# One-hot matmul lookup of four small embedding tables in the prologue of the first half, in place of their row gathers

A Trainium2 kernel in raw Bass, reviewed for correctness before it was run.

## The reference

~~~python
import numpy as np
import jax
import jax.numpy as jnp
def _softmax(x, axis=-1):
    return jax.nn.softmax(x, axis=axis)
def _gelu(x):
    return jax.nn.gelu(x, approximate=True)
def _silu(x):
    return jax.nn.silu(x)
def _sigmoid(x):
    return jax.nn.sigmoid(x)
def _layernorm(x, axis=-1, eps=1e-05):
    m = jnp.mean(x, axis=axis, keepdims=True)
    v = jnp.var(x, axis=axis, keepdims=True)
    return (x - m) / jnp.sqrt(v + eps)
def _scatter_add(tgt, idx, src, axis=0):
    return tgt.at[idx].add(src)
def _segment_sum(src, seg, n):
    return jax.ops.segment_sum(src, seg, n)
kernel_name = 'mk_dlrm_tower_d1_rec_r8_42a78f'
def setup_inputs(seed: int=0):
    np.random.seed(seed)
    _w = jnp.asarray
    def _rec_inputs():
        import jax
        import jax.numpy as jnp
        _tk = jax.random.key(seed)
        dense_ctx = jax.random.normal(jax.random.fold_in(_tk, 190), (2048, 16), jnp.float32)
        ids = jnp.stack([jax.random.randint(jax.random.fold_in(_tk, 200 + f), (2048,), 0, v, jnp.int32) for f, v in enumerate([125000, 12500, 1000, 12500, 12500, 1000, 12500, 12500, 1250, 12500, 1000, 1000, 1250, 1250, 12500, 12500, 1250, 12500, 12500, 125000, 1250, 1250, 12500, 1000, 12500, 12500, 1000, 1000, 1250, 1250, 1000, 1000, 1000, 12500, 1000, 1250, 1000, 1250, 1000, 1000])], axis=1)
        tbl_0 = 0.05 * jax.random.normal(jax.random.fold_in(_tk, 500 + 0), (125000, 64), jnp.float32)
        tbl_1 = 0.05 * jax.random.normal(jax.random.fold_in(_tk, 500 + 1), (12500, 64), jnp.float32)
        tbl_2 = 0.05 * jax.random.normal(jax.random.fold_in(_tk, 500 + 2), (1000, 64), jnp.float32)
        tbl_3 = 0.05 * jax.random.normal(jax.random.fold_in(_tk, 500 + 3), (12500, 64), jnp.float32)
        tbl_4 = 0.05 * jax.random.normal(jax.random.fold_in(_tk, 500 + 4), (12500, 64), jnp.float32)
        tbl_5 = 0.05 * jax.random.normal(jax.random.fold_in(_tk, 500 + 5), (1000, 64), jnp.float32)
        tbl_6 = 0.05 * jax.random.normal(jax.random.fold_in(_tk, 500 + 6), (12500, 64), jnp.float32)
        tbl_7 = 0.05 * jax.random.normal(jax.random.fold_in(_tk, 500 + 7), (12500, 64), jnp.float32)
        tbl_8 = 0.05 * jax.random.normal(jax.random.fold_in(_tk, 500 + 8), (1250, 64), jnp.float32)
        tbl_9 = 0.05 * jax.random.normal(jax.random.fold_in(_tk, 500 + 9), (12500, 64), jnp.float32)
        tbl_10 = 0.05 * jax.random.normal(jax.random.fold_in(_tk, 500 + 10), (1000, 64), jnp.float32)
        tbl_11 = 0.05 * jax.random.normal(jax.random.fold_in(_tk, 500 + 11), (1000, 64), jnp.float32)
        tbl_12 = 0.05 * jax.random.normal(jax.random.fold_in(_tk, 500 + 12), (1250, 64), jnp.float32)
        tbl_13 = 0.05 * jax.random.normal(jax.random.fold_in(_tk, 500 + 13), (1250, 64), jnp.float32)
        tbl_14 = 0.05 * jax.random.normal(jax.random.fold_in(_tk, 500 + 14), (12500, 64), jnp.float32)
        tbl_15 = 0.05 * jax.random.normal(jax.random.fold_in(_tk, 500 + 15), (12500, 64), jnp.float32)
        tbl_16 = 0.05 * jax.random.normal(jax.random.fold_in(_tk, 500 + 16), (1250, 64), jnp.float32)
        tbl_17 = 0.05 * jax.random.normal(jax.random.fold_in(_tk, 500 + 17), (12500, 64), jnp.float32)
        tbl_18 = 0.05 * jax.random.normal(jax.random.fold_in(_tk, 500 + 18), (12500, 64), jnp.float32)
        tbl_19 = 0.05 * jax.random.normal(jax.random.fold_in(_tk, 500 + 19), (125000, 64), jnp.float32)
        tbl_20 = 0.05 * jax.random.normal(jax.random.fold_in(_tk, 500 + 20), (1250, 64), jnp.float32)
        tbl_21 = 0.05 * jax.random.normal(jax.random.fold_in(_tk, 500 + 21), (1250, 64), jnp.float32)
        tbl_22 = 0.05 * jax.random.normal(jax.random.fold_in(_tk, 500 + 22), (12500, 64), jnp.float32)
        tbl_23 = 0.05 * jax.random.normal(jax.random.fold_in(_tk, 500 + 23), (1000, 64), jnp.float32)
        tbl_24 = 0.05 * jax.random.normal(jax.random.fold_in(_tk, 500 + 24), (12500, 64), jnp.float32)
        tbl_25 = 0.05 * jax.random.normal(jax.random.fold_in(_tk, 500 + 25), (12500, 64), jnp.float32)
        tbl_26 = 0.05 * jax.random.normal(jax.random.fold_in(_tk, 500 + 26), (1000, 64), jnp.float32)
        tbl_27 = 0.05 * jax.random.normal(jax.random.fold_in(_tk, 500 + 27), (1000, 64), jnp.float32)
        tbl_28 = 0.05 * jax.random.normal(jax.random.fold_in(_tk, 500 + 28), (1250, 64), jnp.float32)
        tbl_29 = 0.05 * jax.random.normal(jax.random.fold_in(_tk, 500 + 29), (1250, 64), jnp.float32)
        tbl_30 = 0.05 * jax.random.normal(jax.random.fold_in(_tk, 500 + 30), (1000, 64), jnp.float32)
        tbl_31 = 0.05 * jax.random.normal(jax.random.fold_in(_tk, 500 + 31), (1000, 64), jnp.float32)
        tbl_32 = 0.05 * jax.random.normal(jax.random.fold_in(_tk, 500 + 32), (1000, 64), jnp.float32)
        tbl_33 = 0.05 * jax.random.normal(jax.random.fold_in(_tk, 500 + 33), (12500, 64), jnp.float32)
        tbl_34 = 0.05 * jax.random.normal(jax.random.fold_in(_tk, 500 + 34), (1000, 64), jnp.float32)
        tbl_35 = 0.05 * jax.random.normal(jax.random.fold_in(_tk, 500 + 35), (1250, 64), jnp.float32)
        tbl_36 = 0.05 * jax.random.normal(jax.random.fold_in(_tk, 500 + 36), (1000, 64), jnp.float32)
        tbl_37 = 0.05 * jax.random.normal(jax.random.fold_in(_tk, 500 + 37), (1250, 64), jnp.float32)
        tbl_38 = 0.05 * jax.random.normal(jax.random.fold_in(_tk, 500 + 38), (1000, 64), jnp.float32)
        tbl_39 = 0.05 * jax.random.normal(jax.random.fold_in(_tk, 500 + 39), (1000, 64), jnp.float32)
        _rk = jax.random.fold_in(_tk, 7)
        W_top1 = 0.0354441 * jax.random.normal(jax.random.fold_in(_tk, 801), (796, 512), jnp.float32)
        W_top2 = 0.0441942 * jax.random.normal(jax.random.fold_in(_tk, 802), (512, 256), jnp.float32)
        W_top3 = 0.0625 * jax.random.normal(jax.random.fold_in(_tk, 803), (256, 1), jnp.float32)
        b_top1 = jnp.zeros((512,), jnp.float32)
        b_top2 = jnp.zeros((256,), jnp.float32)
        return (dense_ctx, ids, tbl_0, tbl_1, tbl_2, tbl_3, tbl_4, tbl_5, tbl_6, tbl_7, tbl_8, tbl_9, tbl_10, tbl_11, tbl_12, tbl_13, tbl_14, tbl_15, tbl_16, tbl_17, tbl_18, tbl_19, tbl_20, tbl_21, tbl_22, tbl_23, tbl_24, tbl_25, tbl_26, tbl_27, tbl_28, tbl_29, tbl_30, tbl_31, tbl_32, tbl_33, tbl_34, tbl_35, tbl_36, tbl_37, tbl_38, tbl_39, W_top1, b_top1, W_top2, b_top2, W_top3)
    dense_ctx, ids, tbl_0, tbl_1, tbl_2, tbl_3, tbl_4, tbl_5, tbl_6, tbl_7, tbl_8, tbl_9, tbl_10, tbl_11, tbl_12, tbl_13, tbl_14, tbl_15, tbl_16, tbl_17, tbl_18, tbl_19, tbl_20, tbl_21, tbl_22, tbl_23, tbl_24, tbl_25, tbl_26, tbl_27, tbl_28, tbl_29, tbl_30, tbl_31, tbl_32, tbl_33, tbl_34, tbl_35, tbl_36, tbl_37, tbl_38, tbl_39, W_top1, b_top1, W_top2, b_top2, W_top3 = _rec_inputs()
    def _L0_rec_setup():
        import jax, jax.numpy as jnp
        import numpy as np
        B, N, E = (1024, 40, 64)
        P = N * (N - 1) // 2
        def _pair_indices(n):
            row, col = ([], [])
            for i in range(n - 1):
                for j in range(i + 1, n):
                    row.append(i)
                    col.append(j)
            return (np.asarray(row), np.asarray(col))
        key = jax.random.key(seed)
        k1, k2 = jax.random.split(key)
        inputs = jax.random.normal(k1, (B, N, E), dtype=jnp.float32)
        std = float(np.sqrt(2.0 / (E + E)))
        param = jax.random.normal(k2, (E, P, E), dtype=jnp.float32) * std
        return {'inputs': inputs, 'param': param}
    _L0_rec_all = _L0_rec_setup()
    _L0_rec_in = {k: v for k, v in _L0_rec_all.items() if k in ('param',)}
    del _L0_rec_all
    return {'dense_ctx': dense_ctx, 'ids': ids, 'tbl_0': tbl_0, 'tbl_1': tbl_1, 'tbl_2': tbl_2, 'tbl_3': tbl_3, 'tbl_4': tbl_4, 'tbl_5': tbl_5, 'tbl_6': tbl_6, 'tbl_7': tbl_7, 'tbl_8': tbl_8, 'tbl_9': tbl_9, 'tbl_10': tbl_10, 'tbl_11': tbl_11, 'tbl_12': tbl_12, 'tbl_13': tbl_13, 'tbl_14': tbl_14, 'tbl_15': tbl_15, 'tbl_16': tbl_16, 'tbl_17': tbl_17, 'tbl_18': tbl_18, 'tbl_19': tbl_19, 'tbl_20': tbl_20, 'tbl_21': tbl_21, 'tbl_22': tbl_22, 'tbl_23': tbl_23, 'tbl_24': tbl_24, 'tbl_25': tbl_25, 'tbl_26': tbl_26, 'tbl_27': tbl_27, 'tbl_28': tbl_28, 'tbl_29': tbl_29, 'tbl_30': tbl_30, 'tbl_31': tbl_31, 'tbl_32': tbl_32, 'tbl_33': tbl_33, 'tbl_34': tbl_34, 'tbl_35': tbl_35, 'tbl_36': tbl_36, 'tbl_37': tbl_37, 'tbl_38': tbl_38, 'tbl_39': tbl_39, 'W_top1': W_top1, 'b_top1': b_top1, 'W_top2': W_top2, 'b_top2': b_top2, 'W_top3': W_top3, 'L0_rec_param': _L0_rec_in['param']}
def reference(dense_ctx, ids, tbl_0, tbl_1, tbl_2, tbl_3, tbl_4, tbl_5, tbl_6, tbl_7, tbl_8, tbl_9, tbl_10, tbl_11, tbl_12, tbl_13, tbl_14, tbl_15, tbl_16, tbl_17, tbl_18, tbl_19, tbl_20, tbl_21, tbl_22, tbl_23, tbl_24, tbl_25, tbl_26, tbl_27, tbl_28, tbl_29, tbl_30, tbl_31, tbl_32, tbl_33, tbl_34, tbl_35, tbl_36, tbl_37, tbl_38, tbl_39, W_top1, b_top1, W_top2, b_top2, W_top3, L0_rec_param):
    import jax
    import jax.numpy as jnp
    def _L0_rec_ref(inputs, param):
        import jax, jax.numpy as jnp
        import numpy as np
        B, N, E = (1024, 40, 64)
        P = N * (N - 1) // 2
        def _pair_indices(n):
            row, col = ([], [])
            for i in range(n - 1):
                for j in range(i + 1, n):
                    row.append(i)
                    col.append(j)
            return (np.asarray(row), np.asarray(col))
        n = inputs.shape[1]
        rowidx, colidx = _pair_indices(n)
        p = inputs[:, rowidx]
        q = inputs[:, colidx]
        out = jnp.einsum('bie,fie,bif->bi', p, param, q)
        return out[:, None, :]
    e = jnp.stack([tbl_0[ids[:, 0]], tbl_1[ids[:, 1]], tbl_2[ids[:, 2]], tbl_3[ids[:, 3]], tbl_4[ids[:, 4]], tbl_5[ids[:, 5]], tbl_6[ids[:, 6]], tbl_7[ids[:, 7]], tbl_8[ids[:, 8]], tbl_9[ids[:, 9]], tbl_10[ids[:, 10]], tbl_11[ids[:, 11]], tbl_12[ids[:, 12]], tbl_13[ids[:, 13]], tbl_14[ids[:, 14]], tbl_15[ids[:, 15]], tbl_16[ids[:, 16]], tbl_17[ids[:, 17]], tbl_18[ids[:, 18]], tbl_19[ids[:, 19]], tbl_20[ids[:, 20]], tbl_21[ids[:, 21]], tbl_22[ids[:, 22]], tbl_23[ids[:, 23]], tbl_24[ids[:, 24]], tbl_25[ids[:, 25]], tbl_26[ids[:, 26]], tbl_27[ids[:, 27]], tbl_28[ids[:, 28]], tbl_29[ids[:, 29]], tbl_30[ids[:, 30]], tbl_31[ids[:, 31]], tbl_32[ids[:, 32]], tbl_33[ids[:, 33]], tbl_34[ids[:, 34]], tbl_35[ids[:, 35]], tbl_36[ids[:, 36]], tbl_37[ids[:, 37]], tbl_38[ids[:, 38]], tbl_39[ids[:, 39]]], axis=1)
    z = _L0_rec_ref(e, L0_rec_param)
    z = z.reshape(z.shape[0], -1)
    h = jnp.concatenate([z, dense_ctx], axis=1)
    h = jnp.maximum(h @ W_top1 + b_top1, 0.0)
    h = jnp.maximum(h @ W_top2 + b_top2, 0.0)
    y = h @ W_top3
    return y
_drawn_inputs = setup_inputs
def setup_inputs(seed=0):
    import zlib
    import numpy as np
    out = dict(_drawn_inputs(seed))
    spreads = {'b_top1': (0.0, 0.1), 'b_top2': (0.0, 0.1)}
    factors = {}
    for name, (base, spread) in spreads.items():
        noise = np.random.default_rng([zlib.crc32(name.encode()), seed]).standard_normal(out[name].shape)
        drawn = base * np.exp(spread * noise) if base else spread * noise
        out[name] = jnp.asarray(drawn.astype(out[name].dtype))
    for name, factor in factors.items():
        out[name] = (out[name] * factor).astype(out[name].dtype)
    return out
~~~

## The kernel before

This version passed the check below.

~~~python
from contextlib import ExitStack
import concourse.bass as bass
from concourse import mybir
F32 = mybir.dt.float32
F32R = mybir.dt.float32r
I32 = mybir.dt.int32
ALU = mybir.AluOpType
ACT = mybir.ActivationFunctionType
P = 128
FIELDS, E = 40, 64
HALVES = 2
COUPLES = FIELDS // 2
STEPS = COUPLES
CHUNK = 512
QRING, STAGES, WRING, PRING = 6, 7, 4, 3
GATHER_LEAD = STAGES - 1
SUM_LAG = 2
W_LEAD = 3
TOWER_GATHERS = 4
POOL_SPLITS = 8
def pair_index(i, j):
    return i * (2 * FIELDS - 1 - i) // 2 + (j - i - 1)
def plan_units():
    units = []
    for J in range(STEPS - 1):
        units += [(J, [(m, 2 * J + 1), (m, 2 * J + 2)]) for m in range(J + 1)]
    last = STEPS - 1
    units += [(last, [(m + 1, FIELDS - 1), (m, FIELDS - 1)]) for m in range(COUPLES - 2, -1, -2)]
    return units
def tower_kernel(nc, dense_ctx, ids, tables, W_top1, b_top1, W_top2, b_top2, W_top3, param, out):
    B, CTX = dense_ctx.shape
    H1, H2 = W_top1.shape[1], W_top2.shape[1]
    PAIRS = param.shape[1]
    HB = B // HALVES
    BLOCKS = HB // P
    CHUNKS = HB // CHUNK
    M1, M2 = H1 // P, H2 // P
    UNITS = plan_units()
    NU = len(UNITS)
    NT = 2 * NU
    UPG = 32
    GROUPS = -(-NU // UPG)
    first_of_step = {}
    units_of_step = {}
    for u, (J, _) in enumerate(UNITS):
        first_of_step.setdefault(J, u)
        units_of_step[J] = units_of_step.get(J, 0) + 1
    last_tile_of_q = {}
    for u, (_, tiles) in enumerate(UNITS):
        for t, (m, j) in enumerate(tiles):
            last_tile_of_q[j] = 2 * u + t
    def is_single(m, j):
        return 2 * m + 1 == j
    FIRST_COUPLES = [range(2), range(5)]
    turn_in = [{}, {}]
    for J in range(STEPS - 2):
        n = units_of_step[J]
        turn_in[0][first_of_step[J] + n - (1 if J < 6 else 2 if J < 8 else 5)] = J + 2
    for J in range(2, STEPS - 3):
        turn_in[1][first_of_step[J]] = J + 3
    q_hi_in, q_lo_in = [{}, {}], [{}, {}]
    for h in range(HALVES):
        turn_slot = {F: u for u, F in turn_in[h].items()}
        at = lo = -1
        for k in range(1, FIELDS):
            step = (k - 1) // 2
            first = first_of_step[step]
            if k // 2 not in FIRST_COUPLES[h] or k > QRING:
                at = max(at, turn_slot.get(k // 2, 0), first - (7 if k % 2 else 4),
                         first_of_step[step - 2] if step > 2 else 0)
                assert at < first
            q_hi_in[h].setdefault(at, []).append(k)
            for piece in range(CHUNKS):
                lo = max(lo, min(at + 1 + piece, first - 1) if at >= 0 else -1)
                q_lo_in[h].setdefault(lo, []).append((k, piece))
    def q_order(h, k):
        return h * (FIELDS - 1) + max(k - 1, 0)
    DVE_SPLITS = [u < first_of_step[POOL_SPLITS] for u in range(NU)] + [u < W_LEAD for u in range(NU)]
    ctx = ExitStack()
    with ctx:
        def sb(name, shape, dt=F32):
            return ctx.enter_context(nc.sbuf_tensor(name, shape, dt))
        def psum(name, shape):
            return ctx.enter_context(nc.psum_tensor(name, shape, F32))
        def sem(name):
            return ctx.enter_context(nc.semaphore(name))
        idx = sb("idx", [P, B // P, FIELDS], I32)
        stage = sb("stage", [P, STAGES, BLOCKS, 2, E])
        pT = sb("pT", [P, COUPLES, HB])
        q = sb("q", [P, QRING, HB], F32R)
        w_raw = sb("w_raw", [P, WRING, 4 * E])
        w_split = sb("w_split", [P, WRING, 2, 4 * E], F32R)
        prod = sb("prod", [P, PRING, 2, HB])
        zs = sb("zs", [P, GROUPS, HB])
        sel = sb("sel", [P, 62])
        sel_single = sb("sel_single", [P, 62])
        ident = sb("ident", [P, P])
        ctx_rows = sb("ctx_rows", [P, B // P, 32])
        zeros = sb("zeros", [32, H1])
        b1 = sb("b1", [P, M1])
        b2 = sb("b2", [P, M2])
        w3 = sb("w3", [P, M2])
        MLP_COUPLE = 8
        y_sb = pT[0:1, 8, :]
        h2 = pT[:, 9:11, :]
        h1 = pT[:, 11:15, :]
        w2 = pT[:, 15, 0:M1 * H2].rearrange("p (k n) -> p k n", n=H2)
        w1 = pT[:, 16:20, :].rearrange("p a b -> p (a b)")[:, 0:GROUPS * H1].rearrange(
            "p (g n) -> p g n", n=H1)
        w1_rows = nc.dram_tensor("w1_rows", [GROUPS * P, H1], F32, kind="Internal").ap()
        T = [psum(f"T{i}", [P, HB]) for i in range(2)]
        turn = psum("turn", [P, HB])
        z = psum("z", [P, CHUNKS, CHUNK])
        ids_in = sem("ids_in")
        consts_in = sem("consts_in")
        consts_made = sem("consts_made")
        zeroed = sem("zeroed")
        ident_made = sem("ident_made")
        gathered = [sem(f"gathered{i}") for i in range(STAGES)]
        turned = sem("turned")
        p_ready = sem("p_ready")
        q_hi_ready = sem("q_hi_ready")
        q_lo_ready = sem("q_lo_ready")
        w_in = [sem(f"w_in{i}") for i in range(WRING)]
        w_hi_ready = sem("w_hi_ready")
        w_lo_dve = sem("w_lo_dve")
        w_lo_pool = sem("w_lo_pool")
        T_ready = sem("T_ready")
        prod_ready = sem("prod_ready")
        summed = sem("summed")
        z_out = sem("z_out")
        w1_placed = sem("w1_placed")
        tower_in = sem("tower_in")
        layer_done = sem("layer_done")
        layer_out = sem("layer_out")
        y_out = sem("y_out")
        block = ctx.enter_context(nc.Block())
        TOWER_BLOCKS = CHUNKS * (M1 + M2 + 1)
        W1_DMAS = (STEPS - 1) * STEPS // 2 + COUPLES + 1 + 4
        def wait_w_lo(eng, U):
            n = sum(DVE_SPLITS[:U + 1])
            if DVE_SPLITS[U]:
                eng.wait_ge(w_lo_dve, n)
            else:
                eng.wait_ge(w_lo_pool, U + 1 - n)
        w_counts = {}
        total = [0] * WRING
        for U in range(HALVES * NU):
            total[U % WRING] += 32 if UNITS[U % NU][0] < STEPS - 1 else 64
            w_counts[U] = total[U % WRING]
        def tower_bank(n):
            return T[n // 2 % 2][:, CHUNK * (n % 2):CHUNK * (n % 2 + 1)]
        def as_loaded(ap, J):
            return ap if J == STEPS - 1 else ap.rearrange("p (i j e) -> p i j e", j=2, i=2)
        def as_split(ap, J):
            return ap if J == STEPS - 1 else ap.rearrange("p (j i e) -> p i j e", j=2, i=2)
        @block.sync
        def _(sp):
            sp.dma_start(idx[:, :, :], ids.rearrange("(c p) f -> p c f", p=P)).then_inc(ids_in, 16)
            def load_weights(U):
                J, tiles = UNITS[U % NU]
                s = U % WRING
                if U >= WRING:
                    wait_w_lo(sp, U - WRING)
                for half in (0, E):
                    dst = w_raw[half:half + E, s, :]
                    if J < STEPS - 1:
                        m = tiles[0][0]
                        at, step = pair_index(2 * m, 2 * J + 1), FIELDS - 2 - 2 * m
                        src = bass.AP(param.tensor, at * E,
                                      [[PAIRS * E, E], [step * E, 2], [1, 2 * E]])
                        sp.dma_start(dst.rearrange("p (i x) -> p i x", i=2), src).then_inc(w_in[s], 16)
                    else:
                        for t, (m, j) in enumerate(tiles):
                            at, step = pair_index(2 * m, j), FIELDS - 2 - 2 * m
                            src = bass.AP(param.tensor, at * E,
                                          [[PAIRS * E, E], [step * E, 2], [1, E]])
                            sp.dma_start(dst[:, 2 * E * t:2 * E * (t + 1)].rearrange(
                                "p (i e) -> p i e", i=2), src).then_inc(w_in[s], 16)
            def place_w1(u):
                J, tiles = UNITS[u]
                g, v = divmod(u, UPG)
                s, par = divmod(v, 2)
                row = g * P + 64 * par + 2 * s
                if J < STEPS - 1:
                    m = tiles[0][0]
                    step = FIELDS - 2 - 2 * m
                    src = bass.AP(W_top1.tensor, pair_index(2 * m, 2 * J + 1) * H1,
                                  [[H1, 2], [step * H1, 2], [1, H1]])
                    dst = bass.AP(w1_rows.tensor, row * H1, [[32 * H1, 2], [H1, 2], [1, H1]])
                    sp.dma_start(dst, src).then_inc(w1_placed, 16)
                else:
                    for t, (m, j) in enumerate(tiles):
                        step = FIELDS - 2 - 2 * m
                        src = bass.AP(W_top1.tensor, pair_index(2 * m, j) * H1, [[step * H1, 2], [1, H1]])
                        sp.dma_start(w1_rows[row + 32 * t:row + 32 * t + 2, :], src).then_inc(w1_placed, 16)
            def load_tower(h):
                if h == 0:
                    sp.wait_ge(w1_placed, 16 * W1_DMAS)
                sp.wait_ge(prod_ready, h * NT + NT - 20 + 6)
                sp.dma_start(w1, w1_rows.rearrange("(g p) n -> p g n", p=P)).then_inc(tower_in, 16)
                sp.dma_start(w2, W_top2.rearrange("(k p) n -> p k n", p=P)).then_inc(tower_in, 16)
            for U in range(HALVES * NU):
                load_weights(U)
                if U < NU:
                    place_w1(U)
                if U == WRING:
                    base = (GROUPS - 1) * P
                    used = NU % UPG
                    sp.dma_start(w1_rows[base + used:base + used + CTX, :],
                                 W_top1[PAIRS:PAIRS + CTX, :]).then_inc(w1_placed, 16)
                    sp.wait_ge(zeroed, 1)
                    for quad in range(4):
                        a = base + 32 * quad + used + (CTX if quad == 0 else 0)
                        n = base + 32 * (quad + 1) - a
                        sp.dma_start(w1_rows[a:a + n, :], zeros[0:n, :]).then_inc(w1_placed, 16)
                if U == NU + W_LEAD - 1:
                    load_tower(0)
            load_tower(1)
        @block.gpsimd
        def _(pool):
            pool.wait_ge(ids_in, 16)
            def gather(a, n):
                h, F = divmod(a, COUPLES)
                c, x = divmod(n, 2)
                if a >= STAGES and n == 0:
                    pool.wait_ge(turned, a - STAGES + 1)
                pool.indirect_dma_start(
                    out=stage[:, a % STAGES, c, x, :], out_offset=None, in_=tables[2 * F + x][:, :],
                    in_offset=bass.IndirectOffsetOnAxis(ap=idx[:, h * BLOCKS + c, 2 * F + x:2 * F + x + 1], axis=0),
                ).then_inc(gathered[a % STAGES], 16)
            def split_lo(U):
                J = UNITS[U % NU][0]
                s = U % WRING
                pool.wait_ge(w_hi_ready, U + 1)
                pool.tensor_tensor(as_split(w_split[:, s, 1, :], J), as_loaded(w_raw[:, s, :], J),
                                   as_split(w_split[:, s, 0, :], J).bitcast(F32), ALU.subtract).then_inc(w_lo_pool, 1)
            for n in range(2 * BLOCKS):
                gather(0, n)
            pool.wait_ge(ident_made, 1)
            pool.affine_select(out=ident[:, :], in_=ident[:, :], compare_op=ALU.not_equal, fill=1.0,
                               base=0, pattern=[[-1, P]], channel_multiplier=1).then_inc(ident_made, 1)
            for a in range(1, GATHER_LEAD):
                for n in range(2 * BLOCKS):
                    gather(a, n)
            n_of_couple, done = 2 * BLOCKS, 0
            BEHIND = (POOL_SPLITS + 3 - GATHER_LEAD) * n_of_couple
            todo = [(a, n) for a in range(GATHER_LEAD, HALVES * COUPLES) for n in range(2 * BLOCKS)]
            for U in range(HALVES * NU):
                h, u = divmod(U, NU)
                J = UNITS[u][0]
                n, k = units_of_step[J], u - first_of_step[J]
                if U + W_LEAD < HALVES * NU and not DVE_SPLITS[U + W_LEAD]:
                    split_lo(U + W_LEAD)
                if h == 0:
                    upto = min(J * n_of_couple + n_of_couple * (k + 1) // n,
                               BEHIND + max(0, 7 * (u - first_of_step[POOL_SPLITS]) // 4))
                else:
                    upto = (STEPS + TOWER_GATHERS) * n_of_couple + 3 * (u + 1) // 2
                while done < min(upto, len(todo)):
                    gather(*todo[done])
                    done += 1
                if U == NU - 1:
                    while done < (STEPS + TOWER_GATHERS) * n_of_couple:
                        gather(*todo[done])
                        done += 1
        @block.scalar
        def _(act):
            with nc.allow_non_contiguous_dma(reason="biases and the last layer, 1024 values"):
                act.dma_start(b1[:, :], b_top1.rearrange("(m p) -> p m", p=P)).then_inc(consts_in, 16)
                act.dma_start(b2[:, :], b_top2.rearrange("(m p) -> p m", p=P)).then_inc(consts_in, 16)
                act.dma_start(w3[:, :], W_top3.rearrange("(m p) o -> p (m o)", p=P)).then_inc(consts_in, 16)
            act.wait_ge(zeroed, 4)
            used = NU % UPG
            act.dma_start(ctx_rows[:, :, used:used + CTX],
                          dense_ctx.rearrange("(c p) x -> p c x", p=P)).then_inc(consts_in, 16)
            def split_hi(U):
                J = UNITS[U % NU][0]
                s = U % WRING
                act.wait_ge(w_in[s], w_counts[U])
                if U >= WRING:
                    act.wait_ge(T_ready, 2 * (U - WRING) + 2)
                act.copy(as_split(w_split[:, s, 0, :], J), as_loaded(w_raw[:, s, :], J)).then_inc(w_hi_ready, 1)
            def take_couple(h, F):
                act.wait_ge(turned, h * COUPLES + F + 1)
                if h and F == 0:
                    act.wait_ge(prod_ready, h * NT)
                if h and F == MLP_COUPLE:
                    act.wait_ge(y_out, 16 * h)
                act.copy(pT[:, F, :], turn[:, :]).then_inc(p_ready, 1)
            def take_q_hi(h, k):
                Q, side = q_order(h, k), E * (k % 2)
                act.wait_ge(p_ready, h * COUPLES + k // 2 + 1)
                if Q >= QRING:
                    hh, kk = divmod(Q - QRING, FIELDS - 1)
                    act.wait_ge(T_ready, hh * NT + last_tile_of_q[kk + 1] + 1)
                act.copy(q[side:side + E, Q % QRING, :], pT[side:side + E, k // 2, :]).then_inc(q_hi_ready, 1)
            def take_first(h, F):
                take_couple(h, F)
                for k in q_hi_in[h][-1]:
                    if k // 2 == F:
                        take_q_hi(h, k)
            def take_z(h, g):
                G = h * GROUPS + g
                act.wait_ge(summed, h * NU + min(UPG * (g + 1), NU))
                if h:
                    act.wait_ge(layer_done, TOWER_BLOCKS * h)
                act.copy(zs[:, g, 0:CHUNK], z[:, 0, :]).then_inc(z_out, 1)
                act.copy(zs[0:64, g, CHUNK:HB], z[64:P, 1, :]).then_inc(z_out, 1)
                act.copy(zs[64:P, g, CHUNK:HB], z[0:64, 1, :]).then_inc(z_out, 1)
            def tower(h):
                n = TOWER_BLOCKS * h
                def step(f):
                    nonlocal n
                    act.wait_ge(layer_done, n + 1)
                    f(tower_bank(n)).then_inc(layer_out, 1)
                    n += 1
                if h == 0:
                    act.wait_ge(consts_in, 64)
                for c in range(CHUNKS):
                    cols = slice(CHUNK * c, CHUNK * (c + 1))
                    for m in range(M1):
                        step(lambda t: act.activation(h1[:, m, cols], t, ACT.Relu, bias=b1[:, m:m + 1]))
                        F = c * M1 + m + 1
                        if h + 1 < HALVES and F in FIRST_COUPLES[h + 1]:
                            take_first(h + 1, F)
                for c in range(CHUNKS):
                    cols = slice(CHUNK * c, CHUNK * (c + 1))
                    for m in range(M2):
                        step(lambda t: act.activation(h2[:, m, cols], t, ACT.Relu, bias=b2[:, m:m + 1]))
                for c in range(CHUNKS):
                    cols = slice(CHUNK * c, CHUNK * (c + 1))
                    step(lambda t: act.copy(y_sb[:, cols], t[0:1, :]))
                act.wait_ge(layer_out, TOWER_BLOCKS * (h + 1))
                act.dma_start(out[h * HB:(h + 1) * HB, :].rearrange("b o -> o b"), y_sb).then_inc(y_out, 16)
            for U in range(W_LEAD):
                split_hi(U)
            for F in FIRST_COUPLES[0]:
                take_first(0, F)
            for h in range(HALVES):
                for u in range(NU):
                    if h * NU + u + W_LEAD < HALVES * NU:
                        split_hi(h * NU + u + W_LEAD)
                    if u - SUM_LAG + 1 > 0 and (u - SUM_LAG + 1) % UPG == 0:
                        take_z(h, (u - SUM_LAG + 1) // UPG - 1)
                    if u in turn_in[h]:
                        take_couple(h, turn_in[h][u])
                    for k in q_hi_in[h].get(u, []):
                        take_q_hi(h, k)
                if h + 1 < HALVES:
                    take_first(h + 1, 0)
                take_z(h, GROUPS - 1)
                tower(h)
            act.wait_ge(y_out, 16 * HALVES)
        @block.vector
        def _(dve):
            def split_lo(U):
                J = UNITS[U % NU][0]
                s = U % WRING
                dve.wait_ge(w_hi_ready, U + 1)
                dve.tensor_tensor(as_split(w_split[:, s, 1, :], J), as_loaded(w_raw[:, s, :], J),
                                  as_split(w_split[:, s, 0, :], J).bitcast(F32), ALU.subtract).then_inc(w_lo_dve, 1)
            def q_lo(h, k, piece):
                Q, side, other = q_order(h, k), E * (k % 2), E * (1 - k % 2)
                cols = slice(CHUNK * piece, CHUNK * (piece + 1))
                dve.wait_ge(q_hi_ready, Q + 1)
                dve.tensor_tensor(q[other:other + E, Q % QRING, cols], pT[side:side + E, k // 2, cols],
                                  q[side:side + E, Q % QRING, cols].bitcast(F32),
                                  ALU.subtract).then_inc(q_lo_ready, 1)
            def products(h, u, t):
                U = h * NU + u
                m, j = UNITS[u][1][t]
                tile = 2 * U + t
                dve.wait_ge(T_ready, tile + 1)
                dve.wait_ge(p_ready, h * COUPLES + m + 1)
                if U >= PRING:
                    dve.wait_ge(summed, U - PRING + 1)
                dve.tensor_tensor(prod[:, U % PRING, t, :], T[t][:, :], pT[:, m, :],
                                  ALU.mult).then_inc(prod_ready, 1)
            dve.memset(ident[:, :], 0.0).then_inc(ident_made, 1)
            dve.memset(zeros[:, :], 0.0).then_inc(zeroed, 1)
            dve.memset(ctx_rows[:, :, :], 0.0).then_inc(zeroed, 1)
            dve.memset(sel[:, :], 0.0).then_inc(zeroed, 1)
            dve.memset(sel_single[:, :], 0.0).then_inc(zeroed, 1)
            dve.wait_ge(zeroed, 4)
            dve.memset(sel[0:E, 30:31], 1.0).then_inc(consts_made, 1)
            dve.memset(sel[E:P, 31:32], 1.0).then_inc(consts_made, 1)
            dve.memset(sel_single[0:E, 30:31], 1.0).then_inc(consts_made, 1)
            for U in range(W_LEAD):
                split_lo(U)
            for h in range(HALVES):
                for k, piece in q_lo_in[h][-1]:
                    q_lo(h, k, piece)
                for u in range(NU):
                    products(h, u, 0)
                    U = h * NU + u + W_LEAD
                    if U < HALVES * NU and DVE_SPLITS[U]:
                        split_lo(U)
                    pieces = q_lo_in[h].get(u, [])
                    for k, piece in pieces:
                        if k not in q_hi_in[h].get(u, []):
                            q_lo(h, k, piece)
                    products(h, u, 1)
                    for k, piece in pieces:
                        if k in q_hi_in[h].get(u, []):
                            q_lo(h, k, piece)
        @block.tensor
        def _(pe):
            def turn_couple(h, F):
                a = h * COUPLES + F
                if a:
                    pe.wait_ge(p_ready, a)
                pe.wait_ge(gathered[a % STAGES], 16 * 2 * BLOCKS * (a // STAGES + 1))
                for c in range(BLOCKS):
                    mm = pe.transpose(turn[:, P * c:P * (c + 1)],
                                      stage[:, a % STAGES, c, :, :].rearrange("p x e -> p (x e)"), ident[:, :])
                mm.then_inc(turned, 1)
            def bilinear(h, u, t):
                U = h * NU + u
                tile = 2 * U + t
                Q = q_order(h, UNITS[u][1][t][1])
                wait_w_lo(pe, U)
                pe.wait_ge(q_lo_ready, CHUNKS * (Q + 1))
                if h and u == 0:
                    pe.wait_ge(layer_out, TOWER_BLOCKS * h)
                if tile >= 2:
                    pe.wait_ge(prod_ready, tile - 1)
                for c in range(CHUNKS):
                    for part in (0, 1):
                        mm = pe.matmul(T[t][:, CHUNK * c:CHUNK * (c + 1)],
                                       w_split[:, U % WRING, part, P * t:P * (t + 1)],
                                       q[:, Q % QRING, CHUNK * c:CHUNK * (c + 1)],
                                       start=(part == 0), stop=(part == 1))
                mm.then_inc(T_ready, 1)
            def reduce(h, u):
                U = h * NU + u
                g, v = divmod(u, UPG)
                s, par = divmod(v, 2)
                in_group = min(UPG, NU - g * UPG)
                pe.wait_ge(prod_ready, 2 * U + 2)
                if v == 0 and (h or g):
                    pe.wait_ge(z_out, 3 * (h * GROUPS + g))
                for c in range(CHUNKS):
                    for t, (m, j) in enumerate(UNITS[u][1]):
                        quad = 2 * (par if c == 0 else 1 - par) + t
                        pick = sel_single if is_single(m, j) else sel
                        mm = pe.matmul(z[32 * quad:32 * quad + 32, c, :], pick[:, 30 - 2 * s:62 - 2 * s],
                                       prod[:, U % PRING, t, CHUNK * c:CHUNK * (c + 1)],
                                       start=(v < 2), stop=(v + 2 >= in_group))
                mm.then_inc(summed, 1)
            def add_ctx(h):
                if h == 0:
                    pe.wait_ge(consts_in, 64)
                for c in range(BLOCKS):
                    chunk, at = divmod(P * c, CHUNK)
                    quad = 0 if chunk == 0 else 2
                    pe.matmul(z[32 * quad:32 * quad + 32, chunk, at:at + P],
                              ctx_rows[:, h * BLOCKS + c, :], ident[:, :], start=False, stop=False)
            def tower(h):
                n = TOWER_BLOCKS * h
                pe.wait_ge(tower_in, 32 * (h + 1))
                pe.wait_ge(prod_ready, NT * (h + 1))
                def block_of(M, parts):
                    nonlocal n
                    if n >= TOWER_BLOCKS * h + 4:
                        pe.wait_ge(layer_out, n - 3)
                    for i, (w, x) in enumerate(parts):
                        if n == TOWER_BLOCKS * h:
                            pe.wait_ge(z_out, 3 * (GROUPS * h + i + 1))
                        mm = pe.matmul(tower_bank(n)[0:M, :], w, x,
                                       start=(i == 0), stop=(i == len(parts) - 1))
                    mm.then_inc(layer_done, 1)
                    n += 1
                for c in range(CHUNKS):
                    cols = slice(CHUNK * c, CHUNK * (c + 1))
                    for m in range(M1):
                        F = c * M1 + m
                        if F and h + 1 < HALVES and F in FIRST_COUPLES[h + 1]:
                            turn_couple(h + 1, F)
                        block_of(P, [(w1[:, g, P * m:P * (m + 1)], zs[:, g, cols]) for g in range(GROUPS)])
                for c in range(CHUNKS):
                    cols = slice(CHUNK * c, CHUNK * (c + 1))
                    pe.wait_ge(layer_out, TOWER_BLOCKS * h + (c + 1) * M1)
                    for m in range(M2):
                        block_of(P, [(w2[:, k, P * m:P * (m + 1)], h1[:, k, cols]) for k in range(M1)])
                for c in range(CHUNKS):
                    cols = slice(CHUNK * c, CHUNK * (c + 1))
                    pe.wait_ge(layer_out, TOWER_BLOCKS * h + CHUNKS * M1 + (c + 1) * M2)
                    block_of(1, [(w3[:, k:k + 1], h2[:, k, cols]) for k in range(M2)])
            pe.wait_ge(ident_made, 2)
            pe.wait_ge(consts_made, 3)
            for h in range(HALVES):
                if h == 0:
                    for F in FIRST_COUPLES[h]:
                        turn_couple(h, F)
                for u in range(NU + SUM_LAG):
                    if u < NU:
                        bilinear(h, u, 0)
                    if u == NU + SUM_LAG - 1 and h + 1 < HALVES:
                        turn_couple(h + 1, 0)
                    if u >= SUM_LAG:
                        reduce(h, u - SUM_LAG)
                    if u - SUM_LAG == (GROUPS - 1) * UPG + 1:
                        add_ctx(h)
                    if u in turn_in[h]:
                        turn_couple(h, turn_in[h][u])
                    if u < NU:
                        bilinear(h, u, 1)
                tower(h)
def kernel(**inputs):
    import numpy as np
    from concourse import bacc
    from concourse.bass_utils import run_bass_kernel_spmd
    names = (["dense_ctx", "ids"] + [f"tbl_{f}" for f in range(FIELDS)]
             + ["W_top1", "b_top1", "W_top2", "b_top2", "W_top3", "L0_rec_param"])
    nc = bacc.Bacc("TRN2", target_bir_lowering=False, num_devices=1)
    arrays, aps = {}, {}
    for name in names:
        a = np.ascontiguousarray(inputs[name])
        arrays[f"in_{name}"] = a
        aps[name] = nc.dram_tensor(f"in_{name}", a.shape, mybir.dt.from_np(a.dtype), kind="ExternalInput").ap()
    B = inputs["dense_ctx"].shape[0]
    out = nc.dram_tensor("out_y", (B, 1), F32, kind="ExternalOutput").ap()
    tower_kernel(nc, aps["dense_ctx"], aps["ids"], [aps[f"tbl_{f}"] for f in range(FIELDS)],
                 aps["W_top1"], aps["b_top1"], aps["W_top2"], aps["b_top2"], aps["W_top3"],
                 aps["L0_rec_param"], out)
    r = run_bass_kernel_spmd(nc, [arrays], core_ids=[0])
    return r.results[0]["out_y"]
~~~

## The change

The change takes fields 2, 5, 8 and 10 of the first half off the slow indirect-gather path. Each of these small tables is loaded whole into a part of `pT` that is not yet in use and split into high and low float32r parts. The ids are spread over all partitions by a ones-by-diagonal matmul, and one-hot rows against the table slices then sum the embeddings, already transposed, in `z`. The table parts and the one-hot ring borrow the space of `zs`, which is first written much later.

~~~diff
--- before.py
+++ after.py
@@ -17,8 +17,10 @@
 SUM_LAG = 2
 W_LEAD = 3
 TOWER_GATHERS = 4
 POOL_SPLITS = 8
+LOOKUP_FIELDS = range(2, 11)
+LOOKUP_ROWS = 1280
 def pair_index(i, j):
     return i * (2 * FIELDS - 1 - i) // 2 + (j - i - 1)
 def plan_units():
     units = []
@@ -72,8 +74,18 @@
             q_hi_in[h].setdefault(at, []).append(k)
             for piece in range(CHUNKS):
                 lo = max(lo, min(at + 1 + piece, first - 1) if at >= 0 else -1)
                 q_lo_in[h].setdefault(lo, []).append((k, piece))
+    LOOKUPS = [f for f in LOOKUP_FIELDS if tables[f].shape[0] <= LOOKUP_ROWS]
+    SLICES = {f: -(-tables[f].shape[0] // P) for f in LOOKUPS}
+    SLICE_ROWS = 125
+    assert all(SLICES[f] * SLICE_ROWS == tables[f].shape[0] for f in LOOKUPS) and len(LOOKUPS) <= 4
+    slices_before = {f: sum(SLICES[x] for x in LOOKUPS[:n]) for n, f in enumerate(LOOKUPS)}
+    ONEHOTS = 4
+    PART = 11 * E
+    assert all((SLICES[f] + 1) * E <= PART for f in LOOKUPS)
+    def gathered_fields(h, F):
+        return [x for x in (0, 1) if h or 2 * F + x not in LOOKUPS]
     def q_order(h, k):
         return h * (FIELDS - 1) + max(k - 1, 0)
     DVE_SPLITS = [u < first_of_step[POOL_SPLITS] for u in range(NU)] + [u < W_LEAD for u in range(NU)]
     ctx = ExitStack()
@@ -90,8 +102,10 @@
         q = sb("q", [P, QRING, HB], F32R)
         w_raw = sb("w_raw", [P, WRING, 4 * E])
         w_split = sb("w_split", [P, WRING, 2, 4 * E], F32R)
         prod = sb("prod", [P, PRING, 2, HB])
+        with nc.sbuf_tensor("lookup_parts", [P, 4 * PART + ONEHOTS * HB], F32R) as lookup_parts:
+            pass
         zs = sb("zs", [P, GROUPS, HB])
         sel = sb("sel", [P, 62])
         sel_single = sb("sel_single", [P, 62])
         ident = sb("ident", [P, P])
@@ -106,8 +120,23 @@
         h1 = pT[:, 11:15, :]
         w2 = pT[:, 15, 0:M1 * H2].rearrange("p (k n) -> p k n", n=H2)
         w1 = pT[:, 16:20, :].rearrange("p a b -> p (a b)")[:, 0:GROUPS * H1].rearrange(
             "p (g n) -> p g n", n=H1)
+        def looked_table(n):
+            return pT[0:SLICE_ROWS, 8 + n, :]
+        def looked_ids(n):
+            return pT[:, 12 + n, :]
+        def looked_part(n, part):
+            at = PART * (2 * (n % 2) + part)
+            return lookup_parts[0:SLICE_ROWS, at:at + PART]
+        def onehot(i):
+            at = PART * 4 + HB * (i % ONEHOTS)
+            return lookup_parts[0:SLICE_ROWS, at:at + HB]
+        diag = pT[:, 19, :]
+        ids_f = sb("ids_f", [P, max(1, len(LOOKUPS)), BLOCKS])
+        ones = sb("ones", [P, P])
+        row_int = sb("row_int", [P, 16], I32)
+        row_of = sb("row_of", [P, 16])
         w1_rows = nc.dram_tensor("w1_rows", [GROUPS * P, H1], F32, kind="Internal").ap()
         T = [psum(f"T{i}", [P, HB]) for i in range(2)]
         turn = psum("turn", [P, HB])
         z = psum("z", [P, CHUNKS, CHUNK])
@@ -133,8 +162,20 @@
         tower_in = sem("tower_in")
         layer_done = sem("layer_done")
         layer_out = sem("layer_out")
         y_out = sem("y_out")
+        tables_in = sem("tables_in")
+        tables_padded = sem("tables_padded")
+        ids_cast = sem("ids_cast")
+        rows_numbered = sem("rows_numbered")
+        diag_made = sem("diag_made")
+        ids_spread = sem("ids_spread")
+        ids_row = sem("ids_row")
+        table_hi = sem("table_hi")
+        table_lo = sem("table_lo")
+        onehot_made = sem("onehot_made")
+        onehot_used = sem("onehot_used")
+        looked_out = sem("looked_out")
         block = ctx.enter_context(nc.Block())
         TOWER_BLOCKS = CHUNKS * (M1 + M2 + 1)
         W1_DMAS = (STEPS - 1) * STEPS // 2 + COUPLES + 1 + 4
         def wait_w_lo(eng, U):
@@ -147,8 +188,12 @@
         total = [0] * WRING
         for U in range(HALVES * NU):
             total[U % WRING] += 32 if UNITS[U % NU][0] < STEPS - 1 else 64
             w_counts[U] = total[U % WRING]
+        gathers_of, total = {}, [0] * STAGES
+        for a in range(HALVES * COUPLES):
+            total[a % STAGES] += BLOCKS * len(gathered_fields(*divmod(a, COUPLES)))
+            gathers_of[a] = 16 * total[a % STAGES]
         def tower_bank(n):
             return T[n // 2 % 2][:, CHUNK * (n % 2):CHUNK * (n % 2 + 1)]
         def as_loaded(ap, J):
             return ap if J == STEPS - 1 else ap.rearrange("p (i j e) -> p i j e", j=2, i=2)
@@ -156,8 +201,11 @@
             return ap if J == STEPS - 1 else ap.rearrange("p (j i e) -> p i j e", j=2, i=2)
         @block.sync
         def _(sp):
             sp.dma_start(idx[:, :, :], ids.rearrange("(c p) f -> p c f", p=P)).then_inc(ids_in, 16)
+            for n, f in enumerate(LOOKUPS):
+                sp.dma_start(looked_table(n)[:, 0:E * SLICES[f]].rearrange("p (t e) -> p t e", e=E),
+                             tables[f].rearrange("(t p) e -> p t e", p=SLICE_ROWS)).then_inc(tables_in, 16)
             def load_weights(U):
                 J, tiles = UNITS[U % NU]
                 s = U % WRING
                 if U >= WRING:
@@ -218,12 +266,19 @@
                     load_tower(0)
             load_tower(1)
         @block.gpsimd
         def _(pool):
+            pool.iota(row_int[:, :], pattern=[[SLICE_ROWS, 16]], base=0, channel_multiplier=1
+                      ).then_inc(rows_numbered, 1)
+            pool.wait_ge(ident_made, 1)
+            pool.affine_select(out=ident[:, :], in_=ident[:, :], compare_op=ALU.not_equal, fill=1.0,
+                               base=0, pattern=[[-1, P]], channel_multiplier=1).then_inc(ident_made, 1)
             pool.wait_ge(ids_in, 16)
             def gather(a, n):
                 h, F = divmod(a, COUPLES)
                 c, x = divmod(n, 2)
+                if x not in gathered_fields(h, F):
+                    return
                 if a >= STAGES and n == 0:
                     pool.wait_ge(turned, a - STAGES + 1)
                 pool.indirect_dma_start(
                     out=stage[:, a % STAGES, c, x, :], out_offset=None, in_=tables[2 * F + x][:, :],
@@ -234,14 +289,9 @@
                 s = U % WRING
                 pool.wait_ge(w_hi_ready, U + 1)
                 pool.tensor_tensor(as_split(w_split[:, s, 1, :], J), as_loaded(w_raw[:, s, :], J),
                                    as_split(w_split[:, s, 0, :], J).bitcast(F32), ALU.subtract).then_inc(w_lo_pool, 1)
-            for n in range(2 * BLOCKS):
-                gather(0, n)
-            pool.wait_ge(ident_made, 1)
-            pool.affine_select(out=ident[:, :], in_=ident[:, :], compare_op=ALU.not_equal, fill=1.0,
-                               base=0, pattern=[[-1, P]], channel_multiplier=1).then_inc(ident_made, 1)
-            for a in range(1, GATHER_LEAD):
+            for a in range(GATHER_LEAD):
                 for n in range(2 * BLOCKS):
                     gather(a, n)
             n_of_couple, done = 2 * BLOCKS, 0
             BEHIND = (POOL_SPLITS + 3 - GATHER_LEAD) * n_of_couple
@@ -286,9 +336,11 @@
                 if h and F == 0:
                     act.wait_ge(prod_ready, h * NT)
                 if h and F == MLP_COUPLE:
                     act.wait_ge(y_out, 16 * h)
-                act.copy(pT[:, F, :], turn[:, :]).then_inc(p_ready, 1)
+                x = gathered_fields(h, F)
+                part = slice(E * x[0], E * (x[-1] + 1))
+                act.copy(pT[part, F, :], turn[0:E * len(x), :]).then_inc(p_ready, 1)
             def take_q_hi(h, k):
                 Q, side = q_order(h, k), E * (k % 2)
                 act.wait_ge(p_ready, h * COUPLES + k // 2 + 1)
                 if Q >= QRING:
@@ -332,12 +384,36 @@
                     cols = slice(CHUNK * c, CHUNK * (c + 1))
                     step(lambda t: act.copy(y_sb[:, cols], t[0:1, :]))
                 act.wait_ge(layer_out, TOWER_BLOCKS * (h + 1))
                 act.dma_start(out[h * HB:(h + 1) * HB, :].rearrange("b o -> o b"), y_sb).then_inc(y_out, 16)
-            for U in range(W_LEAD):
-                split_hi(U)
-            for F in FIRST_COUPLES[0]:
-                take_first(0, F)
+            def spread_ids(n):
+                act.wait_ge(ids_spread, n + 1)
+                act.copy(looked_ids(n), T[n % 2][:, :]).then_inc(ids_row, 1)
+            def split_table(n, f):
+                cols = slice(0, E * (SLICES[f] + 1))
+                act.wait_ge(tables_in, 16 * (n + 1))
+                act.wait_ge(tables_padded, n + 1)
+                if n >= 2:
+                    act.wait_ge(onehot_used, slices_before[LOOKUPS[n - 1]])
+                act.copy(looked_part(n, 0)[:, cols], looked_table(n)[:, cols]).then_inc(table_hi, 1)
+            def take_looked(f):
+                part = slice(E * (f % 2), E * (f % 2 + 1))
+                act.wait_ge(onehot_used, slices_before[f] + SLICES[f])
+                act.copy(pT[part, f // 2, :], z[0:E, :, :].rearrange("p c n -> p (c n)")).then_inc(looked_out, 1)
+            for n, f in enumerate(LOOKUPS[:2]):
+                split_table(n, f)
+                spread_ids(n)
+            for n, f in enumerate(LOOKUPS):
+                if n + 2 < len(LOOKUPS):
+                    split_table(n + 2, LOOKUPS[n + 2])
+                    spread_ids(n + 2)
+                take_looked(f)
+                if n == 1:
+                    take_first(0, 0)
+                if n == 2:
+                    for U in range(W_LEAD):
+                        split_hi(U)
+                    take_first(0, 1)
             for h in range(HALVES):
                 for u in range(NU):
                     if h * NU + u + W_LEAD < HALVES * NU:
                         split_hi(h * NU + u + W_LEAD)
@@ -376,19 +452,57 @@
                 if U >= PRING:
                     dve.wait_ge(summed, U - PRING + 1)
                 dve.tensor_tensor(prod[:, U % PRING, t, :], T[t][:, :], pT[:, m, :],
                                   ALU.mult).then_inc(prod_ready, 1)
+            def make_diag(n):
+                dve.wait_ge(ids_cast, len(LOOKUPS))
+                dve.wait_ge(ident_made, 2)
+                if n:
+                    dve.wait_ge(ids_spread, n)
+                for c in range(BLOCKS):
+                    dve.tensor_scalar(diag[:, P * c:P * (c + 1)], ident[:, :], ids_f[:, n, c:c + 1],
+                                      None, ALU.mult).then_inc(diag_made, 1)
+            def split_table(n, f):
+                cols = slice(0, E * (SLICES[f] + 1))
+                dve.wait_ge(table_hi, n + 1)
+                dve.tensor_tensor(looked_part(n, 1)[:, cols], looked_table(n)[:, cols],
+                                  looked_part(n, 0)[:, cols].bitcast(F32), ALU.subtract).then_inc(table_lo, 1)
+            def make_onehots(n, f):
+                dve.wait_ge(ids_row, n + 1)
+                for t in range(SLICES[f]):
+                    i = slices_before[f] + t
+                    if i >= ONEHOTS:
+                        dve.wait_ge(onehot_used, i - ONEHOTS + 1)
+                    dve.tensor_scalar(onehot(i), looked_ids(n)[0:SLICE_ROWS, :], row_of[0:SLICE_ROWS, t:t + 1],
+                                      None, ALU.is_equal).then_inc(onehot_made, 1)
             dve.memset(ident[:, :], 0.0).then_inc(ident_made, 1)
+            for n, f in enumerate(LOOKUPS):
+                dve.memset(looked_table(n)[:, E * SLICES[f]:E * (SLICES[f] + 1)], 0.0).then_inc(tables_padded, 1)
+            dve.memset(ones[:, :], 1.0).then_inc(consts_made, 1)
             dve.memset(zeros[:, :], 0.0).then_inc(zeroed, 1)
             dve.memset(ctx_rows[:, :, :], 0.0).then_inc(zeroed, 1)
             dve.memset(sel[:, :], 0.0).then_inc(zeroed, 1)
             dve.memset(sel_single[:, :], 0.0).then_inc(zeroed, 1)
             dve.wait_ge(zeroed, 4)
             dve.memset(sel[0:E, 30:31], 1.0).then_inc(consts_made, 1)
             dve.memset(sel[E:P, 31:32], 1.0).then_inc(consts_made, 1)
             dve.memset(sel_single[0:E, 30:31], 1.0).then_inc(consts_made, 1)
-            for U in range(W_LEAD):
-                split_lo(U)
+            dve.wait_ge(rows_numbered, 1)
+            dve.tensor_copy(row_of[:, :], row_int[:, :]).then_inc(rows_numbered, 1)
+            dve.wait_ge(ids_in, 16)
+            for n, f in enumerate(LOOKUPS):
+                dve.tensor_copy(ids_f[:, n, :], idx[:, 0:BLOCKS, f]).then_inc(ids_cast, 1)
+            for n in range(2):
+                make_diag(n)
+            dve.wait_ge(rows_numbered, 2)
+            for n, f in enumerate(LOOKUPS):
+                split_table(n, f)
+                if n + 2 < len(LOOKUPS):
+                    make_diag(n + 2)
+                make_onehots(n, f)
+                if n == 2:
+                    for U in range(W_LEAD):
+                        split_lo(U)
             for h in range(HALVES):
                 for k, piece in q_lo_in[h][-1]:
                     q_lo(h, k, piece)
                 for u in range(NU):
@@ -409,12 +523,14 @@
             def turn_couple(h, F):
                 a = h * COUPLES + F
                 if a:
                     pe.wait_ge(p_ready, a)
-                pe.wait_ge(gathered[a % STAGES], 16 * 2 * BLOCKS * (a // STAGES + 1))
+                pe.wait_ge(gathered[a % STAGES], gathers_of[a])
+                x = gathered_fields(h, F)
+                x = slice(x[0], x[-1] + 1)
                 for c in range(BLOCKS):
-                    mm = pe.transpose(turn[:, P * c:P * (c + 1)],
-                                      stage[:, a % STAGES, c, :, :].rearrange("p x e -> p (x e)"), ident[:, :])
+                    mm = pe.transpose(turn[0:E * (x.stop - x.start), P * c:P * (c + 1)],
+                                      stage[:, a % STAGES, c, x, :].rearrange("p x e -> p (x e)"), ident[:, :])
                 mm.then_inc(turned, 1)
             def bilinear(h, u, t):
                 U = h * NU + u
                 tile = 2 * U + t
@@ -487,13 +603,43 @@
                     cols = slice(CHUNK * c, CHUNK * (c + 1))
                     pe.wait_ge(layer_out, TOWER_BLOCKS * h + CHUNKS * M1 + (c + 1) * M2)
                     block_of(1, [(w3[:, k:k + 1], h2[:, k, cols]) for k in range(M2)])
             pe.wait_ge(ident_made, 2)
-            pe.wait_ge(consts_made, 3)
+            pe.wait_ge(consts_made, 4)
+            def spread_ids(n):
+                if n >= 2:
+                    pe.wait_ge(ids_row, n - 1)
+                for c in range(CHUNKS):
+                    pe.wait_ge(diag_made, BLOCKS * n + BLOCKS // CHUNKS * (c + 1))
+                    mm = pe.matmul(T[n % 2][:, CHUNK * c:CHUNK * (c + 1)], ones[:, :],
+                                   diag[:, CHUNK * c:CHUNK * (c + 1)], start=True, stop=True)
+                mm.then_inc(ids_spread, 1)
+            def look_up(n, f):
+                if n:
+                    pe.wait_ge(looked_out, n)
+                pe.wait_ge(table_lo, n + 1)
+                for t in range(SLICES[f]):
+                    i = slices_before[f] + t
+                    pe.wait_ge(onehot_made, i + 1)
+                    for part, table in enumerate((looked_part(n, 0), looked_part(n, 1))):
+                        for c in range(CHUNKS):
+                            mm = pe.matmul(z[:, c, :], table[:, E * t:E * (t + 2)],
+                                           onehot(i)[:, CHUNK * c:CHUNK * (c + 1)],
+                                           start=(t + part == 0), stop=(t + 1 == SLICES[f] and part == 1))
+                    mm.then_inc(onehot_used, 1)
+            for n in range(2):
+                spread_ids(n)
+            for n, f in enumerate(LOOKUPS):
+                if n + 2 < len(LOOKUPS):
+                    spread_ids(n + 2)
+                look_up(n, f)
+                if n == 1:
+                    turn_couple(0, 0)
+                if n == 2:
+                    turn_couple(0, 1)
+            pe.wait_ge(ids_row, len(LOOKUPS))
+            pe.wait_ge(looked_out, len(LOOKUPS))
             for h in range(HALVES):
-                if h == 0:
-                    for F in FIRST_COUPLES[h]:
-                        turn_couple(h, F)
                 for u in range(NU + SUM_LAG):
                     if u < NU:
                         bilinear(h, u, 0)
                     if u == NU + SUM_LAG - 1 and h + 1 < HALVES:
~~~

## The check

The check is the build for the chip, then a run in the instruction-level simulator with its race detector on. The run must end, and the outputs must be finite and agree with the reference within bounds. The ways it can end:

A. it passes
B. a data race: two accesses to the same memory (SBUF, PSUM or DRAM) that nothing orders, a PSUM bank conflict among them
C. a semaphore race: a wait that different increments can meet, or an increment or clear that is not ordered with a wait and can change what the wait sees
D. deadlock or hang: instructions wait on each other for ever, whether the build finds the cycle, the simulator stops, or the run times out
E. NaN or inf turns up in an output or on the way
F. wrong values: finite, but they differ from the reference by more than the check allows
G. a read of memory that was never written or still holds another tile's data, or an access out of bounds
H. the build refuses the kernel: no space, an operand or instruction that the hardware rules do not allow, or a check of the builder such as low-precision accumulation
I. the chip stops the program with an error

## The review, before the run

**Configuration.** The tables with at most 1280 rows among fields 2..10 are 2, 5, 8 and 10. `SLICES` is 8, 8, 10, 8 with 125 rows each, so `slices_before` is 0, 8, 16, 26. The largest part is 11·64 = 704 columns, which equals `PART`.

**SBUF space and aliasing.** `lookup_parts` takes 6912 floats and `zs` takes 7168, so the released space lies wholly under `zs`. The total is about 209,250 bytes per partition, under 208 KiB. The first `take_z` waits on `summed`, which PE raises after every lookup matmul. Those matmuls in turn waited for the DVE and ACT writes. Safe if a released handle may still be used.

**`pT` reuse.** Tables sit in couples 8–11, id rows in 12–15, and the diagonal in 19. All are consumed before PE passes `pe.wait_ge(looked_out, len(LOOKUPS))`, and the couples are overwritten later. Safe.

**Rings.**
- `diag` has one buffer, and `dve.wait_ge(ids_spread, n)` guards it.
- `T[n % 2]` is guarded by `pe.wait_ge(ids_row, n - 1)`.
- The one-hot ring of 4 waits for `i - ONEHOTS + 1`.
- `split_table(2)` and `split_table(3)` wait for `onehot_used` 8 and 16, exactly when lookups 0 and 1 have ended.
- `z` is guarded by `looked_out`.

**Deadlock.** PE runs spread 0, 1, 2, lookup 0, spread 3, lookup 1, turn 0, lookup 2, turn 1, lookup 3. DVE makes diagonal 2 before one-hots 0 and diagonal 3 before one-hots 1. ACT needs `onehot_used` 8 before `take_looked(2)`, and nothing in lookup 0 needs that ACT step. DVE's `split_lo` at n = 2 waits for `split_hi`, which ACT issues after `onehot_used` 26. No cycle.

**Gather counts.** `gathers_of` accumulates 8 or 16 gathers per couple. The early `return` could skip the `turned` wait, but the reduced couples 1, 2, 4, 5 are all below `STAGES`. Safe.

**Layouts and uninitialised reads.** The diagonal puts id `128c+p` in column `128c+p`, matching the transposes. Slice `t`, partition `p` is row `125t+p`, matching `row_of`. The 128-column stationary runs into the next slice, and the last one is padded by a memset. Only `z[0:E]` is read. Half couples go to the correct partitions: fields 2, 8, 10 low, field 5 high.

**ACT reading its own `pT` writes.** `take_looked` raises `looked_out`. PE waits on it, and ACT later waits on `onehot_used`, `turned` or `T_ready`. Ordered.

**Numerics.** Ids below 1250 are exact in fp32, and a high and low part added in PSUM keep the accuracy of the existing splits.

**Least trusted: `tables_in`.** SP issues four DMAs back to back, each `.then_inc(tables_in, 16)`, with no wait between them. ACT then waits piecewise: `act.wait_ge(tables_in, 16 * (n + 1))`, that is 16, 32, 48, 64. Only the wait for 64 names a definite set of completions. The wait for 16, which must mean that table 2 has landed, can be met by the completion of table 5, 8 or 10, or by a mix of partial counts.

The Trainium skill, "DMA: Bandwidth & Descriptors", says completion is not FIFO per issuing engine and asks for one semaphore per in-flight transfer. By its rule 125 partitions give k = 5, so 11 of each 16 increments are posted at once. Four DMAs in flight can thus show 44 with no data landed, past both 16 and 32. The read at risk is `act.copy(looked_part(n, 0)[:, cols], looked_table(n)[:, cols])`, and DVE's subtraction after it.

The rest of the kernel avoids this. `w_in` and `gathered` have one semaphore per slot, while `consts_in`, `w1_placed` and `tower_in` are waited at full totals. No line orders the four table loads, so this suspicion stays open. A checker that treats one queue as FIFO would let it through.

Chances: A 0.18, B 0.07, C 0.65, D 0.02, E 0.01, F 0.02, G 0.01, H 0.03, I 0.01.

Forecast: C

## The result

The version failed with a semaphore race.

~~~text
SemaphoreRace: Activation (I-4111) waits for semaphore $132 tables_in >= 16, which can be met by SP (I-53) (incremented it to 16) and also by SP (I-56) (incremented it to 64): on hardware the wait may pass after either.
~~~

## The repair

A later version passed the same check. Against the failing version:

~~~diff
--- before.py
+++ after.py
@@ -390,7 +390,7 @@
                 act.copy(looked_ids(n), T[n % 2][:, :]).then_inc(ids_row, 1)
             def split_table(n, f):
                 cols = slice(0, E * (SLICES[f] + 1))
-                act.wait_ge(tables_in, 16 * (n + 1))
+                act.wait_ge(tables_in, 16 * len(LOOKUPS))
                 act.wait_ge(tables_padded, n + 1)
                 if n >= 2:
                     act.wait_ge(onehot_used, slices_before[LOOKUPS[n - 1]])
~~~

## Why

**The fault.** In its loop over `LOOKUPS`, the sync engine starts four table loads, each `.then_inc(tables_in, 16)`. Nothing waits between them, so all four can be in flight together on one semaphore.

The scalar engine consumes that semaphore piecewise in `split_table`, with `act.wait_ge(tables_in, 16 * (n + 1))`. The tables kept by the size filter are those of fields 2, 5, 8 and 10, so n runs from 0 to 3 and the waits are 16, 32, 48 and 64.

The wait for 16 belongs to n = 0 only. The copy behind it, `act.copy(looked_part(n, 0)[:, cols], looked_table(n)[:, cols])`, needs the table of field 2. A count of 16 does not name that load: any one of the four can supply it, or parts of several.

**The message.** The tool names the wait `tables_in >= 16` and two increments that can meet it. One took the count to 16 (I-53), the other to 64 (I-56). The semaphore gets exactly four increments of 16, so 64 is the total. The span from I-53 to I-56 holds four consecutive numbers, which fits the four loads of that loop.

In the simulated order one load came first and another last, but no instruction enforces that order. By the message, the load that brought the count to 64 could also meet the wait for 16.

**Arithmetic for the engines.** The Trainium skill, "DMA: Bandwidth & Descriptors", says a load from a hardware queue runs on k engines and its remaining 16 − k increments are posted at once. Both sides of these loads have 125 as their slowest dimension, so its rule gives k = 5 and 11 early increments.

| Loads issued | Early count, no data landed |
|---|---|
| 1 | 11 |
| 2 | 22, past the wait for 16 |
| 4 | 44, past the wait for 32 |

The wait for 48 needs only 4 more from any of the four loads. Only 64 means that all the data are there.

**The repair.** Its one changed line makes every call wait for `16 * len(LOOKUPS)`, which is 64. That is the sum of all increments the semaphore ever gets, so it can be reached only when every load has completed. The order of completion no longer matters.

This is a cure and not only a silenced check: the scalar engine's copy now follows all four loads. The vector engine's subtraction follows too, because `dve.wait_ge(table_hi, n + 1)` places it after that copy. After n = 0 the same wait is already met and holds nothing up. It cannot add a deadlock, since the four loads come before any wait on the sync engine.

The price is that the first split waits for all four tables. Nothing shown measures it. One semaphore per table would keep the overlap (not run).

**What has nothing to do with it.** The neighbouring `act.wait_ge(tables_padded, n + 1)` has the same stepwise form, but its increments come from memsets on one engine. The repair left it alone and the check passed. The overlay under `zs`, the one-hot ring, the reuse of `T` and `z` and the changed gather counts also stayed as they were.

**What stays open.** Only the wait for 16 is reported. Whether the waits for 32 and 48 would have been reported after it was not run, though the same reasoning covers them.

## On a chip

It can do harm on a chip: the scalar engine may copy bytes of `pT` before the table has landed, so the looked-up embeddings can come out wrong with no error raised. This rests on the Trainium skill's "DMA: Bandwidth & Descriptors", which reports stale reads on trn2 when two DMAs in flight shared a semaphore. This kernel itself was not run on a chip.

## The review in hindsight

The review named the cause and chose the right letter. The step that decided it was asking of each wait which completions it identifies: "Only the wait for 64 names a definite set of completions." It then worked the doubt out with numbers: k = 5, 11 increments posted early per load, 44 for four loads.

It also compared the place with the kernel's other load semaphores, which are kept per slot or waited at the full total of the loads that can have been issued by then (`tower_in` at 32, then 64, with the second pair of loads held back until the second half). `tables_in` stood out as the one waited at less than that. The remark that only 64 is definite is what the repair uses.

It hedged that a checker treating one queue as FIFO would let the fault through; the message shows that this one does not. The suspicions it closed on the overlay, the rings, deadlock and the counts agree with the repaired version, which passed with those lines unchanged.

## What to carry to other kernels

When several DMAs are started without a wait between them and share a semaphore, a wait for part of the total does not say which one has landed, even if all come from one queue. Check that such a wait asks for everything that can have been issued on the semaphore by then, or that each transfer that must be told apart has its own semaphore. When a change adds a group of loads, list every threshold waited on and ask which sets of increments can reach it; stepwise counts of one engine's own memsets passed here, while stepwise counts of DMAs in flight together did not.
